# A change to a kernel

A Trainium2 kernel in raw Bass. Each change is traced through the code before it is run; then its result is given, and at the end why.

## The inputs

From the reference program:

~~~python
kernel_name = 'mk_decoder_preln_d4_seqx_r8_b63dd3'
~~~

The reference program's inputs, by name, type and shape:

~~~text
x: float32 [8, 128, 128]
ctx_1024: float32 [8, 128, 128]
mask_Bx1xSxS2_ik1: int32 [8, 1, 128, 128]
L0_attn_Wi: float32 [128, 128]
L0_attn_Wf: float32 [128, 128]
L0_attn_Wg: float32 [128, 128]
L0_attn_Wo: float32 [128, 128]
L0_attn_ni: float32 [128]
L0_attn_nf: float32 [128]
L0_attn_ng: float32 [128]
L0_attn_no: float32 [128]
L0_attn_nout: float32 [128]
L0_xattn_Wq: float32 [128, 128]
L0_xattn_Wk: float32 [128, 128]
L0_xattn_Wv: float32 [128, 128]
L0_xattn_Wo: float32 [128, 128]
L0_xattn_q_norm_w: float32 [8]
L0_xattn_k_norm_w: float32 [8]
L0_ffn_Wg: float32 [128, 8]
L0_ffn_bg: float32 [8]
L0_ffn_We: float32 [8, 128, 128]
L0_ffn_be: float32 [8, 128]
L1_attn_WQ: float32 [128, 128]
L1_attn_WK: float32 [128, 128]
L1_attn_WV: float32 [128, 128]
L1_attn_WO: float32 [128, 128]
L1_xattn_Wq: float32 [128, 128]
L1_xattn_bq: float32 [128]
L1_xattn_Wkv: float32 [128, 256]
L1_xattn_bkv: float32 [256]
L1_xattn_Wo: float32 [128, 128]
L1_xattn_bo: float32 [128]
L1_ffn_Wg: float32 [128, 6]
L1_ffn_bg: float32 [6]
L1_ffn_W1: float32 [6, 128, 256]
L1_ffn_b1: float32 [6, 256]
L1_ffn_W2: float32 [6, 256, 128]
L1_ffn_b2: float32 [6, 128]
L2_attn_Wq: float32 [128, 128]
L2_attn_Wk: float32 [128, 128]
L2_attn_Wv: float32 [128, 128]
L2_attn_Wo: float32 [128, 128]
L2_attn_omega: float32 [128, 64]
L2_attn_W1: float32 [128, 512]
L2_attn_b1: float32 [512]
L2_attn_W2: float32 [512, 128]
L2_attn_b2: float32 [128]
L2_attn_gamma: float32 [128]
L2_attn_beta: float32 [128]
L2_xattn_Wq: float32 [128, 128]
L2_xattn_bq: float32 [128]
L2_xattn_Wk: float32 [128, 128]
L2_xattn_bk: float32 [128]
L2_xattn_Wv: float32 [128, 128]
L2_xattn_bv: float32 [128]
L2_xattn_Wo: float32 [128, 128]
L2_xattn_bo: float32 [128]
L2_ffn_gate_w: float32 [16, 128]
L2_ffn_w_gate: float32 [16, 128, 64]
L2_ffn_w_up: float32 [16, 128, 64]
L2_ffn_w_down: float32 [16, 64, 128]
L2_ffn_sw_gate: float32 [128, 64]
L2_ffn_sw_up: float32 [128, 64]
L2_ffn_sw_down: float32 [64, 128]
L3_attn_W_KQV: float32 [384, 128]
L3_attn_W_O: float32 [128, 128]
L3_xattn_Wk: float32 [128, 128]
L3_xattn_Wv: float32 [128, 128]
L3_xattn_bv: float32 [128]
L3_xattn_Wq: float32 [128, 128]
L3_xattn_bq: float32 [128]
L3_xattn_Wo: float32 [128, 128]
L3_xattn_bo: float32 [128]
L3_ffn_routing_token: float32 [128]
L3_ffn_light_gamma: float32 [128]
L3_ffn_light_w1: float32 [128, 64]
L3_ffn_light_b1: float32 [64]
L3_ffn_light_w2: float32 [64, 128]
L3_ffn_light_b2: float32 [128]
L3_ffn_heavy_gamma: float32 [128]
L3_ffn_heavy_w1: float32 [128, 512]
L3_ffn_heavy_b1: float32 [512]
L3_ffn_heavy_w2: float32 [512, 128]
L3_ffn_heavy_b2: float32 [128]
~~~

## The kernel

This version passes the check below. Parts that the changes do not touch are left out, as marked.

~~~python
from contextlib import ExitStack
import numpy as np
import concourse.bass as bass
from concourse import mybir
F32 = mybir.dt.float32
BF16 = mybir.dt.bfloat16
I32 = mybir.dt.int32
ALU = mybir.AluOpType
ACT = mybir.ActivationFunctionType
AX = mybir.AxisListType
P = 128
B = 8
GB = 4
GROUPS = B // GB
W4 = GB * P
H = 16
HD = P // H
HG = 4
VW = 32
E0, E1, E2, K2 = 8, 6, 16, 8
HID1 = 256
HE2 = 64
MH, MD = 2, 64
MAGIC = 12582912.0
NEG = -1.0e30
LAYERS = ["pre", "L0a", "L0x", "L0f", "L1a", "L1x", "L1f", "L2a", "L2x", "L2f", "L3a", "L3x", "L3f"]
DESCENT = 50
ROUND = 6
PICKED = float(min(128 * 9 // 8, P))
STAGES = len(LAYERS) - 1
EVEN_FIRST = np.concatenate([np.arange(h * HD, (h + 1) * HD) for h in [*range(0, H, 2), *range(1, H, 2)]])
# ... lines 32 to 48 left out
ROWS = [("ni", P), ("nf", P), ("ng", P), ("nout", P), ("no", P), ("qn", HD), ("kn", HD), ("bg0", E0), ("bg1", E1),
        ("L1x_bv", P), ("L1x_bo", P), ("L2a_b2", P), ("L2x_bv", P), ("L2x_bo", P), ("L3x_bv", P), ("L3x_bo", P),
        ("L3f_lb2", P), ("L3f_hb2", P), ("L3f_rt", P)]
COLS = [("L1x_bq", 1), ("L1x_bk", 1), ("L2x_bq", 1), ("L2x_bk", 1), ("L3x_bq", 1), ("L1f_b1", 2 * E1),
        ("L2a_b1", 4), ("gamma", 1), ("beta", 1), ("L3f_lg", 1), ("L3f_lb1", 1), ("L3f_hg", 1), ("L3f_hb1", 4)]
CONSTS = [("ident", P), ("heads", HG), ("heads_x", HG), ("c0", HD), ("s0", HD), ("c3", HD), ("s3", HD), ("keepT", P), ("tri", E0 * E0), ("ident3", E2)]
BCONSTS = [("identb", P), ("causalb", P), ("alibi", H * P)]
def offsets(plan):
    at, out = 0, {}
    for name, n in plan:
        out[name] = (at, n)
        at += n
    return out, at
WPLAN = weight_plan()
WOFF, NW = offsets([x for v in WPLAN.values() for x in v])
ROFF, NR = offsets(ROWS)
COFF, NC = offsets(COLS)
KOFF, NK = offsets(CONSTS)
BOFF, NB = offsets(BCONSTS)
def weave(*programs):
    at = [next(p, None) for p in programs]
    while any(a is not None for a in at):
        i = min((a, i) for i, a in enumerate(at) if a is not None)[1]
        at[i] = next(programs[i], None)
def build(nc, x_d, ctx_d, mask_d, w_d, r_d, c_d, k_d, b_d, out_d, marks):
    stack = ExitStack()
    known = dict(marks)
    def sb(name, shape, dt=F32):
        return stack.enter_context(nc.sbuf_tensor(name, shape, dt))
# ... lines 78 to 104 left out
            def own(name, shape, dt=F32):
                return sb(f"{name}{g}", shape, dt)
# ... lines 107 to 144 left out
    ps = stack.enter_context(nc.psum_tensor("ps", [P, 8 * 512], F32))
    def banks_of(g):
        def bank(i, n=1):
            return ps[:, (4 * g + i) * 512:(4 * g + i + n) * 512]
        return bank
    all_banks = ps[:, :].rearrange("p (b c) -> p b c", c=512)
    def pair(g, half):
        return all_banks[:, 4 * g + 2 * half:4 * g + 2 * half + 2, :]
    def heads_of(pr2):
        return pr2.rearrange("p i (j k) -> p i j k", j=HG)
    def w(name, rows=P):
        at, n = WOFF[name]
        return wt[0:rows, at:at + n]
    def row(name, rows=P):
        at, n = ROFF[name]
        return rowt[0:rows, at:at + n]
    def col(name, i=0, rows=P):
        return colt[0:rows, COFF[name][0] + i:COFF[name][0] + i + 1]
    def const(name):
        at, n = KOFF[name]
        return kt[:, at:at + n]
    def four(t):
        return t.rearrange("p (b d) -> p b d", b=GB)
    ident = const("ident")
    def bconst(name):
        at, n = BOFF[name]
        return bt[:, at:at + n]
    identb = bconst("identb")
    causalb = bconst("causalb")
    alibi = bconst("alibi").rearrange("p (h k) -> p h k", k=P)
    loaded = {n: stack.enter_context(nc.semaphore(f"loaded_{n}"))
              for n in list(WPLAN) + ["rows", "consts", "alibi", "x0", "x1", "ctx0", "ctx1", "mask0", "mask1"]}
    stored = stack.enter_context(nc.semaphore("stored"))
    descent = stack.enter_context(nc.semaphore("descent_step"))
    semaphores = {f"pre_{e}": stack.enter_context(nc.semaphore(f"pre_{e}")) for e in ("tensor", "vector", "gpsimd")}
    semaphores |= {f"{l}_{e}{g}": stack.enter_context(nc.semaphore(f"{l}_{e}{g}"))
                   for l in LAYERS[1:] for e in ("tensor", "vector", "scalar", "gpsimd") for g in range(GROUPS)}
    class Steps:
        def __init__(self, who, group=None):
            self.who, self.group, self.count = who, group, {}
        def begin(self, layer):
            self.layer = layer
            self.sem = f"{layer}_{self.who}" + ("" if self.group is None else str(self.group))
        def step(self, name=None):
            n = self.count[self.sem] = self.count.get(self.sem, 0) + 1
            if name is not None:
                marks[self.group, f"{self.layer}.{name}"] = (self.sem, n)
            return semaphores[self.sem], 1
        def at(self, name, group=None):
            g = None if name.startswith("pre.") else self.group if group is None else group
            sem, n = known.get((g, name), ("pre_vector", 1))
            return semaphores[sem], n
        def last(self, back=0):
            return semaphores[self.sem], self.count[self.sem] - back
    def beat(turn, k=0):
        return 30 + 10 * turn + k
    BEHIND = {"L0f": 5.5, "L1x": 4.5, "L1f": 10.5, "L2x": 4.5, "L2f": 5.5, "L3x": 4.5}
    def ahead(n, l, k):
        return n - 1, (35 + k / 10 if l == "L2x" else beat(2 * GB + 1, k))
    SCALES = {l: (float(P if l == "L2x" else HD) ** -0.5,) * 2 for l in ("L0x", "L1a", "L2x", "L3a")}
    SCALES["L1x"] = (float(HD) ** -0.5, 0.5)
    UNITS = 2 * GB
    HH = H // 2
    LEAD = 3
    LAST_BIAS = {"L1x": "L1x_bo", "L2a": "L2a_b2", "L2x": "L2x_bo", "L3x": "L3x_bo", "L3f": "L3f_lb2"}
    def keys_of(t, b):
        return t.KT[:, b * P:(b + 1) * P].unsqueeze(1).to_broadcast([P, HG, P])
    def own_head(l):
        return const("heads_x" if l == "L1x" else "heads").unsqueeze(2).to_broadcast([P, HG, P])
# ... lines 214 to 216 left out
        def load_weights(l):
            at = WOFF[WPLAN[l][0][0]][0]
            n = sum(c for _, c in WPLAN[l])
            sp.dma_start(wt[:, at:at + n], w_d[:, at:at + n]).then_inc(loaded[l], 16)
# ... lines 221 to 242 left out
    def _(pool):
# ... lines 244 to 255 left out
        def program(g):
            s, t = Steps("gpsimd", g), tiles[g]
            def rsqrt(out, src, name):
                pool.wait_ge(*s.at(f"{s.layer}.{name}"))
                pool.tensor_tensor(out, src, negh[:, :], ALU.pow).then_inc(*s.step(name + "_r"))
            def spread_keys(n, l):
                first = 0 if l in ("L1x", "L2x") else 1
                for b in range(first, GB):
# ... lines 264 to 267 left out
                    if b == first:
                        pool.wait_ge(*s.at(f"{l}.KT"))
                        if l == "L0x":
                            for other in range(GROUPS):
                                pool.wait_ge(*s.at("L0x.qrot", other))
                        if first == 0:
                            pool.wait_ge(*s.at(f"{l}.xn"))
                    if b >= 2:
                        pool.wait_ge(*s.at(f"{l}.S{b - 2}"))
# ... lines 277 to 279 left out
            def add_bias(n, phase, l):
                if l in LAST_BIAS:
                    yield n, phase
                    pool.wait_ge(*s.at(f"{l}.xn"))
                    pool.tensor_tensor(t.x[:, :, :], t.x[:, :, :], row(LAST_BIAS[l]).unsqueeze(1).to_broadcast([P, GB, P]), ALU.add)\
                        .then_inc(*s.step("xb"))
            for n, l in enumerate(LAYERS[1:STAGES + 1]):
# ... lines 287 to 304 left out
                if l == "L0f":
                    for e in range(2, E0, 2):
                        yield n, 22 + 4 * e
                        pool.wait_ge(*s.at(f"L0f.x{e}.{GB - 1}"))
                        if e > 2:
                            pool.wait_ge(*s.last())
                        pool.tensor_tensor(t.hid[:, 0, :], t.hid[:, 0, :], t.hid[:, e // 2, :], ALU.add).then_inc(*s.step(f"sum{e}"))
                if l in ("L2f", "L3f"):
                    yield n, 2
# ... lines 314 to 317 left out
    def _(pe):
        def mm(out, lhsT, rhs, start=True, stop=True, **k):
            return pe.matmul(out, lhsT, rhs, start=start, stop=stop, **k)
# ... lines 321 to 323 left out
        def program(g):
            s, t, bank = Steps("tensor", g), tiles[g], banks_of(g)
            x, xn, xnT, ctxT, QT, KT, pr, PT, hid = t.x, t.xn, t.xnT, t.ctxT, t.QT, t.KT, t.pr, t.PT, t.hid
            def seq(bk, b):
                return bank(bk)[:, b * P:(b + 1) * P]
            def turn_rows(bk, src, name):
                for b in range(GB):
                    ins = pe.transpose(seq(bk, b), src[:, b, :], ident)
                ins.then_inc(*s.step(name))
            def project_rows(bk, srcT, weight, name):
                for b in range(GB):
                    ins = mm(seq(bk, b), srcT[:, b * P:(b + 1) * P], weight)
                ins.then_inc(*s.step(name))
            def project_cols(bk, srcT, weight, name):
                mm(bank(bk), weight, srcT[:, :]).then_inc(*s.step(name))
            def attend(n, l):
                def masked(b, r):
                    out = bank(r)
                    if l == "L1x":
                        mm(out, identb, alibi[:, HG * r:HG * r + HG, :], stop=False)
                    else:
                        mask = t.dmask[:, b, :] if l == "L2x" else causalb
                        mm(out, identb, mask.unsqueeze(1).to_broadcast([P, HG, P]), stop=False)
                def scores(b):
                    pe.wait_ge(*s.at(f"{l}.keys{b}"))
                    for i in range(GB):
                        r = 32 * i
                        ins = mm(bank(i), QT[r:r + 32, b * P:(b + 1) * P], t.KTm[r:r + 32, b % 2, :, :], start=False, tile_position=(r, 0))
                    ins.then_inc(*s.step(f"S{b}"))
                def turned(u):
                    pe.wait_ge(*s.at(f"{l}.sub{u}"))
                    for j in range(HH):
                        ins = pe.transpose(heads_of(pair(g, u % 2))[:, j // HG, j % HG, :], pr[:, (u % 2) * HH + j, :], ident)
                    ins.then_inc(*s.step(f"T{u}"))
                def weighted(u):
                    b, half = divmod(u, 2)
                    pe.wait_ge(*s.at(f"{l}.exp{u}"))
                    for j in range(HH):
                        at = 32 * (j % HG)
                        ins = mm(bank(2 * half)[at:at + 32, j // HG * P:(j // HG + 1) * P], t.vaug[:, b, HH * half + j, :], PT[:, half * HH + j, :],
                                 tile_position=(0, at))
                    ins.then_inc(*s.step(f"O{u}"))
                def back(b):
                    for i in range(GB):
                        ins = pe.transpose(seq((b + 1) % GB, i), t.ot[b][:, i * P:(i + 1) * P], ident)
                    ins.then_inc(*s.step(f"OR{b}"))
# ... lines 370 to 408 left out
                    yield n, beat(2 * GB + 1, 2)
                pe.wait_ge(*s.at(f"{l}.OT{UNITS - 1}"))
                back(1)
                back(GB - 1)
            def out_proj(n, l, weight):
                yield n, (beat(2 * GB - 1, 8) if g == 0 else 130)
                pe.wait_ge(*s.at(f"{l}.co{GB - 1}"))
                turn_rows(3 * g, t.co, "coTp")
                yield n, (beat(2 * GB + 1, 1) if g == 0 else 131)
                pe.wait_ge(*s.at(f"{l}.coT"))
                project_rows(3 - 3 * g, t.coT, weight, "y")
            def gates(bk, weight, n):
                for b in range(GB):
                    ins = mm(bank(bk)[:, b * n:(b + 1) * n], xnT[:, b * P:(b + 1) * P], weight)
                ins.then_inc(*s.step("lg"))
            def turn_keys():
                pe.wait_ge(*s.at("L0a.x"))
                pe.wait_ge(*s.at("L0x.krot"))
                turn_rows(1, t.td, "KTp")
            def turn_gates(n, l, k, phase):
                yield n, phase
                pe.wait_ge(*s.at(f"{l}.gw"))
                for b in range(GB):
                    ins = pe.transpose(bank(3)[0:k, b * P:(b + 1) * P], t.gw[:, b, 0:k], ident)
                ins.then_inc(*s.step("gwTp"))
            def gate_bias(n, l, k, bias, phase):
                yield n, phase
                pe.wait_ge(*s.at(f"{l}.gwT"))
                for b in range(GB):
                    ins = mm(seq(3, b), t.gwTT[0:k, b * P:(b + 1) * P], bias)
                ins.then_inc(*s.step("gb"))
            for n, l in enumerate(LAYERS[1:STAGES + 1]):
# ... lines 441 to 457 left out
                        for h in range(MH):
                            r = slice(MD * h, MD * h + MD)
                            ins = mm(seq(h, m), w(f"L2a_w{'qk'[m]}")[r, :], w("L2a_om")[r, :], tile_position=(MD * h, 0))
                    ins.then_inc(*s.step("zwp"))
                if l not in ("L0a", "L3f"):
                    yield n, (BEHIND[l] if g and l in BEHIND else 2)
                    pe.wait_ge(*s.at(f"{l}.xn"))
                    turn_rows(3, xn, "xnTp")
                if l == "L0a":
                    yield n, 2
                    pe.wait_ge(loaded[f"ctx{g}"], 16)
                    turn_rows(3, t.cin, "cTp")
                    yield n, 4
                    pe.wait_ge(*s.at("L0a.q3"))
                    pe.wait_ge(*s.at("L0a.q3a"))
# ... lines 473 to 488 left out
                    if g == GROUPS - 1:
                        yield n, 7
                        pe.wait_ge(*p.at("pre.gwn"))
                        pe.transpose(bank(3)[:, 0:E2], gwn[:, :], ident[0:E2, 0:E2]).then_inc(*p.step("gwTp"))
                    yield n, 12.5
                    pe.wait_ge(*s.at("L0a.ctxT"))
                    if g == 0:
                        pe.wait_ge(loaded["L0x"], 16)
                    pe.wait_ge(*s.at("L0a.ms1"))
                    project_rows(2, ctxT, w("L0x_wk"), "k")
# ... lines 499 to 509 left out
                if l in ("L0x", "L3a"):
# ... lines 511 to 514 left out
                        project_rows(1, xnT, w("L3a_wk"), "k")
                        project_rows(2, xnT, w("L3a_wv"), "v")
                    if l == "L0x" and g == 0:
                        yield n, 6
                        turn_keys()
                    yield n, 8
                    pe.wait_ge(*s.at(f"{l}.qrot"))
                    turn_rows(0, t.tc, "QTp")
                    if l == "L3a":
                        pe.wait_ge(*s.at("L3a.krot"))
                        turn_rows(1, t.td, "KTp")
                    elif g == GROUPS - 1:
                        turn_keys()
                    yield n, 20
                    yield from attend(n, l)
                    yield from out_proj(n, l, w(f"{l}_wo"))
                if l == "L1a":
                    yield n, 4
                    pe.wait_ge(*s.at("L1a.xnT"))
                    project_cols(0, xnT, w("L1a_wq"), "q")
                    project_cols(1, xnT, w("L1a_wk"), "k")
# ... lines 536 to 542 left out
                if l == "L0f":
                    yield n, 4
                    pe.wait_ge(*s.at("L0f.xnT"))
                    gates(3, w("L0f_wg"), E0)
                    for e in range(E0):
                        yield n, (5 if e < 3 else 10 + 4 * e)
                        if e >= 3:
                            pe.wait_ge(*s.at(f"L0f.x{e - 3}.{GB - 1}"))
                        for b in range(GB):
                            ins = mm(seq(e % 3, b), xnT[:, b * P:(b + 1) * P], w("L0f_we")[:, e * P:(e + 1) * P])
# ... lines 553 to 557 left out
                if l == "L1f":
                    yield n, 4
                    pe.wait_ge(*s.at("L1f.xnT"))
                    gates(3, w("L1f_wg"), E1)
                    def hidden(e):
                        for c in range(2):
                            k = 2 * e + c
                            if k >= 2:
                                pe.wait_ge(*s.at(f"L1f.h{k - 2}"))
                            mm(bank(c), w("L1f_w1")[:, k * P:(k + 1) * P], xnT[:, :]).then_inc(*s.step(f"a{k}"))
                    yield n, 10
                    hidden(0)
                    for e in range(E1):
# ... lines 571 to 576 left out
                        yield n, 22 + 4 * e
                        pe.wait_ge(*s.at(f"L1f.h{2 * e + 1}"))
                        if e:
                            pe.wait_ge(*s.at(f"L1f.x{e - 1}.{GB - 1}"))
                        for b in range(GB):
                            for c in range(2):
# ... lines 583 to 585 left out
                if l == "L2a":
                    def features(m, b):
                        return bank(2 * m, 2)[:, MH * b * P:MH * (b + 1) * P]
# ... lines 589 to 613 left out
                    for h in range(MH):
                        pe.wait_ge(*s.at(f"L2a.Am{h}"))
                        for b in range(GB):
                            ins = mm(bank(h)[:, b * (MD + 1):(b + 1) * (MD + 1)], pr[:, GB * h + b, :], t.vv[:, b, h, :])
                        ins.then_inc(*s.step(f"O{h}"))
                    yield n, (22, 24.5)[g]
                    pe.wait_ge(*s.at("L2a.co3"))
                    turn_rows(2, t.co, "coTp")
                    yield n, (22.7, 26)[g]
                    pe.wait_ge(*s.at("L2a.coT"))
                    project_rows(3, t.coT, w("L2a_wo"), "y")
                    yield n, (25, 30)[g]
                    pe.wait_ge(*s.at("L2a.hn"))
                    turn_rows(2, t.tc, "hTp")
                    yield n, (28, 34)[g]
                    pe.wait_ge(*s.at("L2a.hT"))
# ... lines 630 to 637 left out
                if l == "L2f":
                    yield n, 4
                    pe.wait_ge(*s.at("L2f.xnT"))
                    gates(3, gwT[:, :], E2)
                    def gate_up(c):
                        if c:
                            pe.wait_ge(*s.at(f"L2f.mul{c - 1}"))
                        r = P if c < 8 else HE2
                        mm(bank(0)[0:r, :], w("L2f_wg")[:, c * P:(c + 1) * P] if c < 8 else w("L2f_sg"), xnT[:, :]).then_inc(*s.step(f"g{c}"))
                        mm(bank(1)[0:r, :], w("L2f_wu")[:, c * P:(c + 1) * P] if c < 8 else w("L2f_su"), xnT[:, :]).then_inc(*s.step(f"u{c}"))
                    for c in range(LEAD):
                        yield n, 5 + 4 * c
                        gate_up(c)
                    yield n, 16
                    pe.wait_ge(*s.at("L2f.gws"))
                    gwsTp = bank(2).bitcast(BF16)
                    for b in range(GB):
                        ins = pe.transpose(gwsTp[0:3 * E2, b * P:(b + 1) * P], t.gws[:, b, :, :].rearrange("p s e -> p (s e)"), identb)
                    ins.then_inc(*s.step("gwsTp"))
                    yield n, 18
                    pe.wait_ge(*s.at("L2f.gwsT"))
                    for c in range(10):
                        yield n, 20 + 4 * c
                        if c < 8:
                            if c:
                                pe.wait_ge(*s.at(f"L2f.act{c - 1}"))
                            mm(bank(2), pairs[:, c * P:(c + 1) * P], t.gwsT[:, :]).then_inc(*s.step(f"spread{c}"))
                        if c >= 1:
                            d = c - 1
                            r = P if d < 8 else HE2
                            pe.wait_ge(*s.at(f"L2f.act{d}" if d < 8 else "L2f.mul8"))
                            for b in range(GB):
                                ins = mm(seq(3, b), hid[0:r, d % 4, b * P:(b + 1) * P],
# ... lines 671 to 675 left out
                if l == "L3x":
                    yield n, 4
                    pe.wait_ge(*s.at("L3x.xnT"))
                    project_cols(0, xnT, w("L3x_wq"), "q")
                    yield n, 6
                    pe.wait_ge(*s.at("L3x.QT"))
                    pe.wait_ge(*s.at("L3x.KT"))
                    for b in range(GB):
                        ins = mm(seq(3, b), QT[:, b * P:(b + 1) * P], KT[:, b * P:(b + 1) * P])
                    ins.then_inc(*s.step("S"))
                    yield n, 10
                    pe.wait_ge(*s.at("L3x.p"))
                    turn_rows(0, pr, "Tp")
                    yield n, 12
                    pe.wait_ge(*s.at("L3x.V"))
                    pe.wait_ge(*s.at("L3x.PT"))
                    for b in range(GB):
                        ins = mm(seq(1, b), t.tc[:, b, :], PT[:, b, :])
                    ins.then_inc(*s.step("O"))
                    yield n, 14
                    pe.wait_ge(*s.at("L3x.coT"))
                    project_rows(2, t.coT, w("L3x_wo"), "y")
                if l == "L3f":
                    if g == GROUPS - 1:
                        yield n, 3
                        pe.wait_ge(*s.at("L3f.rs", 0))
                        pe.wait_ge(*s.at("L3f.rs"))
                        pe.transpose(bank(2)[0:B, 0:P], rt_s[:, :], ident).then_inc(*s.step("sT"))
                    yield n, 4
                    pe.wait_ge(*s.at("L3f.xr"))
# ... lines 706 to 725 left out
                    for b in range(GB):
                        if g == GROUPS - 1 and b == 2:
                            pe.wait_ge(*s.at("L3f.f"))
                            pe.transpose(banks_of(0)(3)[:, 0:B], rt_e[:, :], ident[0:B, 0:B]).then_inc(*s.step("fT"))
                        for c in range(4):
                            ins = mm(seq(2, b), hid[:, c, b * P:(b + 1) * P], w("L3f_hw2")[:, c * P:(c + 1) * P], start=False,
# ... lines 732 to 735 left out
    def _(act):
# ... lines 737 to 740 left out
        def program(g):
            s, t, bank = Steps("scalar", g), tiles[g], banks_of(g)
            QT, KT, pr, PT, hid, tc = t.QT, t.KT, t.pr, t.PT, t.hid, t.tc
            def read(out, src, need, name):
                act.wait_ge(*s.at(f"{s.layer}.{need}"))
                act.activation(out, src, ACT.Copy).then_inc(*s.step(name))
            def rounded(k, name):
                act.wait_ge(*s.at(f"L0a.{name}_s"))
                for i in range(k - k // 3, k):
                    act.activation(t.ta[:, i, :], t.ta[:, i, :], ACT.Identity, scale=t.s12b[:, i:i + 1], bias=magic[:, 0:1]).then_inc(*s.step(name + "a"))
            def logarithm(m, need):
                part = slice(m * GB * H, (m + 1) * GB * H)
                act.wait_ge(*s.at(need))
                act.activation(t.y2[:, part], t.v2[:, part], ACT.Ln, bias=tiny[:, 0:1], scale=1.0 / HD).then_inc(*s.step("log"))
            def inverse_root(m, name):
                part = slice(m * GB * H, (m + 1) * GB * H)
                act.wait_ge(*s.last())
                act.activation(t.y2[:, part], t.y2[:, part], ACT.Exp, scale=-0.5).then_inc(*s.step(name))
            def values():
                act.wait_ge(*s.at(f"{s.layer}.v"))
                V = bank(2).rearrange("p (b h d) -> p b h d", b=GB, h=H)
                act.activation(t.vaug[:, :, :, 0:HD], V, ACT.Copy).then_inc(*s.step("vaug"))
            def attend(n, l):
                def exponentials(u):
                    half = u % 2
                    act.wait_ge(*s.at(f"{l}.T{u}"))
                    if u >= 2:
                        act.wait_ge(*s.at(f"{l}.O{u - 2}"))
                    act.activation(PT[:, half * HH:(half + 1) * HH, :].rearrange("p (i j) k -> p i j k", i=2), heads_of(pair(g, half)),
                                   ACT.Exp, scale=SCALES[l][half]).then_inc(*s.step(f"exp{u}"))
                def weighted_out(u):
                    b, half = divmod(u, 2)
                    read(t.ot[b][:, 2 * half * P:2 * (half + 1) * P], bank(2 * half)[:, 0:2 * P], f"O{u}", f"OT{u}")
                for b in range(GB):
                    turn = 2 * b + g
                    yield n, beat(turn - 1, 5)
                    exponentials(2 * b)
                    yield n, beat(turn, 0)
                    exponentials(2 * b + 1)
                    weighted_out(2 * b)
                    weighted_out(2 * b + 1)
                yield n, (beat(2 * GB - 1, 8) if g == 0 else 130)
                read(t.coT[:, :], bank(3 * g), "coTp", "coT")
            for n, l in enumerate(LAYERS[1:STAGES + 1]):
# ... lines 785 to 802 left out
                if l == "L2a" and g == 0:
                    yield n, 0.5
                    act.wait_ge(*s.at("L2a.zwp"))
                    act.activation(zw[:, :].rearrange("p (m h k) -> p m h k", m=2, h=MH),
                                   bank(0, MH).rearrange("p (h c) -> p h c", h=MH)[:, :, 0:2 * P].rearrange("p h (m k) -> p m h k", m=2), ACT.Copy, scale=float(MD) ** -0.25).then_inc(*s.step("zw"))
                yield n, ((7.85 if l == "L1f" else BEHIND[l]) if g and l in BEHIND else 2)
                if l not in ("L0a", "L3f"):
                    read(t.xnT[:, :], bank(3), "xnTp", "xnT")
                if l == "L0a":
# ... lines 812 to 820 left out
                    for b in range(GB):
                        act.activation(tc[:, b, :], bank(1)[:, b * P:(b + 1) * P], ACT.Exp, scale=t.ndeq[:, b:b + 1]).then_inc(*s.step("ef"))
                    yield n, 8
                    act.wait_ge(*s.at("L0a.u"))
                    act.activation(t.tb, four(bank(0)), ACT.Square).then_inc(*s.step("i2"))
                    act.activation(t.ta[:, GB:2 * GB, :], t.td[:, :, :], ACT.Square).then_inc(*s.step("u2"))
                    yield n, 9
# ... lines 828 to 830 left out
                    act.wait_ge(*s.last())
                    act.activation(tc[:, :, :], tc[:, :, :], ACT.Exp, scale=-float(P)).then_inc(*s.step("f128"))
                    yield n, 12.5
                    act.wait_ge(*s.at("L0a.k"))
                    act.activation(t.ta[:, GB:2 * GB, :], four(bank(2)), ACT.Square).then_inc(*s.step("ksq"))
                    read(t.td[:, :, :], four(bank(2)), "k", "kraw")
                    yield n, 13
# ... lines 838 to 973 left out
    def _(dve):
        def wide(v, n=P):
            return v.unsqueeze(2).to_broadcast([P, v.shape[1], n])
        def over(v, n=GB):
            return v.unsqueeze(1).to_broadcast([P, n, v.shape[1]])
# ... lines 979 to 1016 left out
        def program(g):
# ... lines 1018 to 1020 left out
            def variance(src, eps, name):
                for b in range(GB):
                    dve.bn_stats(t.st[:, b, :], src[:, b, :]).then_inc(*s.step())
                for b in range(GB):
                    dve.wait_ge(*s.last(GB - 1))
                    dve.bn_aggr(t.mv[:, b, :], t.st[:, b, :]).then_inc(*s.step())
                dve.wait_ge(*s.last())
                dve.tensor_scalar(t.ve[:, :], t.mv[:, :, 1], eps, None, ALU.add).then_inc(*s.step(name))
            def square_norm(mul, add, op):
                dve.wait_ge(*s.at(f"{s.layer}.var_r"))
                dve.tensor_tensor(s4[:, 0:GB], t.rs[:, :], t.rs[:, :], ALU.mult).then_inc(*s.step())
                dve.wait_ge(*s.last())
                dve.tensor_tensor(s4[:, 0:GB], s4[:, 0:GB], t.mv[:, :, 1], ALU.mult).then_inc(*s.step())
                dve.wait_ge(*s.last())
                dve.tensor_scalar(s4[:, 0:GB], s4[:, 0:GB], mul, add, ALU.mult, op).then_inc(*s.step("ms"))
            def squares(src):
                for b in range(GB):
                    dve.scalar_tensor_tensor(tb[:, b, :], src[:, b, :], 1.0, src[:, b, :], ALU.mult, ALU.mult,
                                             accum_out=s4[:, b:b + 1]).then_inc(*s.step())
                dve.wait_ge(*s.last())
            def mean_square(src, eps, name):
                squares(src)
                dve.tensor_scalar(s4[:, 0:GB], s4[:, 0:GB], 1.0 / P, eps, ALU.mult, ALU.add).then_inc(*s.step(name))
            def by_rms(dst, src, weight=None):
                for b in range(GB):
                    if weight is None:
                        dve.tensor_scalar(dst[:, b, :], src[:, b, :], s4b[:, b:b + 1], None, ALU.mult).then_inc(*s.step())
                    else:
                        dve.scalar_tensor_tensor(dst[:, b, :], src[:, b, :], s4b[:, b:b + 1], row(weight), ALU.mult, ALU.mult).then_inc(*s.step())
                dve.wait_ge(*s.last())
            def rounded(k, name):
                for i in range(k - k // 3):
                    dve.tensor_scalar(ta[:, i, :], ta[:, i, :], s12b[:, i:i + 1], MAGIC, ALU.mult, ALU.add).then_inc(*s.step(name))
            def scale_of(k, factor, name):
                dve.wait_ge(*s.last())
                dve.tensor_scalar(s12[:, 0:k], s12[:, 0:k], 1e-5, None, ALU.max).then_inc(*s.step())
                dve.wait_ge(*s.last())
                dve.reciprocal(s12b[:, 0:k], s12[:, 0:k]).then_inc(*s.step())
                dve.wait_ge(*s.last())
                every = s12b[:, 0:k].rearrange("p (j b) -> p j b", b=GB)
                dve.scalar_tensor_tensor(every, every, 127.0, over(factor, k // GB), ALU.mult, ALU.mult).then_inc(*s.step(name + "_s"))
                dve.wait_ge(*s.last())
                rounded(k, name)
            def mean_of_heads(m, name):
                part = t.v2[:, m * GB * H:(m + 1) * GB * H]
                dve.tensor_reduce(part, ta[:, m * GB:m * GB + GB, :].rearrange("p b (h d) -> p (b h) d", h=H), AX.X, ALU.add).then_inc(*s.step(name))
            def rotate(v, cos, sin, out, name, swap):
                h = GB * H
                tmp = ta[:, 8:12, :].rearrange("p b (h d) -> p (b h) d", h=H)
                o = out[:, :, :].rearrange("p b (h d) -> p (b h) d", h=H)
                dve.tensor_tensor(o, v, cos.unsqueeze(1).to_broadcast([P, h, HD]), ALU.mult).then_inc(*s.step())
                one, two = (slice(0, HD // 2), slice(HD // 2, HD)) if swap == "half" else (slice(0, HD, 2), slice(1, HD, 2))
                for a, b in ((one, two), (two, one)):
                    dve.tensor_tensor(tmp[:, :, a], v[:, :, b], sin[:, a].unsqueeze(1).to_broadcast([P, h, HD // 2]), ALU.mult).then_inc(*s.step())
                dve.wait_ge(*s.last())
                dve.tensor_tensor(out[:, :, :], out[:, :, :], ta[:, 8:12, :], ALU.add).then_inc(*s.step(name))
                dve.wait_ge(*s.last())
            def first_keys(l):
                dve.wait_ge(*s.at(f"{l}.KT"))
                dve.tensor_tensor(t.KTm[:, 0, :, :], keys_of(t, 0), own_head(l), ALU.mult).then_inc(*s.step("keys0"))
            def attend(n, l):
                def normal():
                    dve.wait_ge(*s.at(f"{l}.OR1"))
                    O = all_banks[:, 4 * g + 1:4 * g + GB, :].rearrange("p b (h d) -> p b h d", h=H)
                    dve.reciprocal(t.rc3[:, :, :], O[:, :, :, HD]).then_inc(*s.step())
                    dve.wait_ge(*s.last())
                    dve.tensor_tensor(t.co[:, 0:GB - 1, :].rearrange("p b (h d) -> p b h d", h=H), O[:, :, :, 0:HD],
                                      t.rc3[:, :, :].unsqueeze(3).to_broadcast([P, GB - 1, H, HD]), ALU.mult).then_inc(*s.step(f"co{GB - 2}"))
                def normal_last():
                    dve.wait_ge(*s.at(f"{l}.OR{GB - 1}"))
                    O = bank(0).rearrange("p (h d) -> p h d", h=H)
                    dve.reciprocal(t.rc[:, :], O[:, :, HD]).then_inc(*s.step())
                    dve.wait_ge(*s.last())
                    dve.tensor_tensor(t.co[:, GB - 1, :].rearrange("p (h d) -> p h d", h=H), O[:, :, 0:HD],
                                      wide(t.rc[:, :], HD), ALU.mult).then_inc(*s.step(f"co{GB - 1}"))
                if l in ("L1a", "L3a"):
                    yield n, 19
                    first_keys(l)
                if l in ("L1x", "L2x"):
                    yield (ahead(n, l, 6) if g == 0 and l in BEHIND else (n, 3))
                    dve.wait_ge(*s.at(f"{l}.v"))
                    dve.tensor_tensor(t.vaug[:, :, :, 0:HD], bank(2).rearrange("p (b h d) -> p b h d", b=GB, h=H),
                                      row(f"{l}_bv").rearrange("p (h d) -> p h d", h=H).unsqueeze(1).to_broadcast([P, GB, H, HD]), ALU.add)\
                       .then_inc(*s.step("vaug"))
                for u in range(UNITS):
                    b, half = divmod(u, 2)
                    yield n, beat(2 * b + g, 1 + half)
                    S, top = heads_of(pair(g, half)), t.mx[:, half, :].rearrange("p (i j) -> p i j", i=2)
                    dve.wait_ge(*s.at(f"{l}.S{b}"))
                    dve.tensor_reduce(top, S, AX.X, ALU.max).then_inc(*s.step())
                    if u >= 2:
                        dve.wait_ge(*s.at(f"{l}.T{u - 2}"))
                    dve.wait_ge(*s.last())
                    dve.tensor_tensor(pr[:, half * HH:(half + 1) * HH, :].rearrange("p (i j) k -> p i j k", i=2), S,
                                      top.unsqueeze(3).to_broadcast([P, 2, HG, P]), ALU.subtract).then_inc(*s.step(f"sub{u}"))
                yield n, beat(2 * GB + (-1, 1)[g], 3)
                normal()
                yield n, beat(2 * GB + (-1, 1)[g], 4)
                normal_last()
            def add(n, l, bk, need="y", name="x", phase=200):
                yield n, phase
                dve.wait_ge(*s.at(f"{l}.{need}"))
                if l in LAST_BIAS:
                    dve.wait_ge(*s.at(f"{l}.xb"))
                dve.tensor_tensor(x[:, :, :], four(bank(bk)), x[:, :, :], ALU.add).then_inc(*s.step(name))
                dve.wait_ge(*s.last())
            def top2(n, l, k, bias):
                yield n, 6
                dve.wait_ge(*s.at(f"{l}.lg"))
                L = lg[:, :, 0:k]
# ... lines 1131 to 1160 left out
            def mix(n, l, experts, banks, phase):
                for e in experts:
# ... lines 1163 to 1168 left out
                    if e == experts[len(experts) // 2 - 1]:
                        yield n, phase(e) + 1
                        dve.wait_ge(*s.last())
                        dve.wait_ge(*s.at(f"{l}.gb"))
                        dve.tensor_tensor(x[:, :, :], four(bank(3)), x[:, :, :], ALU.add).then_inc(*s.step())
                        dve.wait_ge(*s.last())
                dve.wait_ge(*s.last())
                if l == "L0f":
                    yield n, 199
                    dve.wait_ge(*s.at(f"L0f.sum{E0 - 2}"))
                    dve.tensor_tensor(x[:, :, :], four(t.hid[:, 0, :]), x[:, :, :], ALU.add).then_inc(*s.step())
                    dve.wait_ge(*s.last())
            for n, l in enumerate(LAYERS[1:STAGES + 1]):
                s.begin(l)
                early = g == 0 and l in BEHIND
                yield (ahead(n, l, 1) if early else (n, 0))
                if l == "L0a":
                    dve.wait_ge(loaded[f"x{g}"], 16)
                variance(x, 1e-5, "var")
                yield (ahead(n, l, 5) if early else (n, 1))
                dve.wait_ge(*s.at(f"{l}.var_r"))
                for b in range(GB):
                    dve.tensor_scalar(xn[:, b, :], x[:, b, :], t.mv[:, b, 0:1], t.rs[:, b:b + 1], ALU.subtract, ALU.mult).then_inc(*s.step("xn"))
                if l == "L0a":
                    yield n, 2
# ... lines 1194 to 1197 left out
                    for j, nm in enumerate(("ni", "nf", "ng")):
                        dve.tensor_tensor(ta[:, j * GB:(j + 1) * GB, :], xn[:, :, :], over(row(nm)), ALU.mult).then_inc(*s.step())
                    dve.wait_ge(*s.last())
                    dve.tensor_reduce(s12[:, 0:12], ta, AX.X, ALU.max, apply_absolute_value=True).then_inc(*s.step())
# ... lines 1202 to 1221 left out
                    I = four(bank(0))
# ... lines 1223 to 1246 left out
                    def variance_of(total, eps, name):
                        dve.wait_ge(*s.last())
                        dve.tensor_tensor(var, f, f, ALU.mult).then_inc(*s.step())
                        dve.wait_ge(*s.last())
                        dve.scalar_tensor_tensor(var, var, 1.0 / P, total, ALU.mult, ALU.mult).then_inc(*s.step())
                        dve.wait_ge(*s.last())
                        dve.tensor_scalar(var, var, eps, None, ALU.add).then_inc(*s.step(name))
# ... lines 1254 to 1285 left out
                    def rotate_keys():
                        raw = ta[:, GB:2 * GB, :].rearrange("p b (h d) -> p (b h) d", h=H)
                        dve.wait_ge(*s.at("L0x.kroot"))
                        dve.tensor_tensor(raw, td[:, :, :].rearrange("p b (h d) -> p (b h) d", h=H),
                                          wide(t.y2[:, GB * H:2 * GB * H], HD), ALU.mult).then_inc(*s.step())
                        dve.wait_ge(*s.last())
                        rotate(raw, cw[1][:, :], sw[1][:, :], td, "krot", "half")
# ... lines 1293 to 1323 left out
                if l == "L2a":
                    def feature(m):
                        dve.wait_ge(*s.at(f"L2a.ze{m}"))
                        dve.tensor_scalar(pr[:, 8 * m:8 * m + 8, :], pr[:, 8 * m:8 * m + 8, :], float(P) ** -0.5, 1e-6, ALU.mult, ALU.add).then_inc(*s.step(f"phi{m}"))
                    for m in range(2):
                        yield n, 7 + 2 * g + m + (1 if g == 1 and m == 1 else 0)
                        dve.wait_ge(*s.at(f"L2a.z{m}"))
                        Z = bank(2 * m, 2).rearrange("p (h k) -> p h k", k=P)
# ... lines 1332 to 1344 left out
                    O = bank(0, MH).rearrange("p (h c) -> p h c", h=MH)[:, :, 0:GB * (MD + 1)].rearrange("p h (b d) -> p h b d", b=GB)
# ... lines 1346 to 1370 left out
                    def times_up(c):
                        r = P if c < 8 else HE2
                        dve.wait_ge(*s.at(f"L2f.silu{c}"))
                        dve.wait_ge(*s.at(f"L2f.u{c}"))
                        if c >= 4:
                            dve.wait_ge(*s.at(f"L2f.down{c - 4}"))
                        dve.tensor_tensor(hid[0:r, c % 4, :], bank(1)[0:r, :], hid[0:r, 4 + c % 2, :], ALU.mult)\
                           .then_inc(*s.step(f"mul{c}"))
# ... lines 1379 to 1417 left out
                if l == "L3x":
# ... lines 1419 to 1423 left out
                    S = four(bank(3))
                    dve.tensor_reduce(s4[:, 0:GB], S, AX.X, ALU.max).then_inc(*s.step())
                    dve.wait_ge(*s.last())
                    dve.tensor_tensor(pr[:, 0:GB, :], S, wide(s4[:, 0:GB]), ALU.subtract).then_inc(*s.step("sub"))
# ... lines 1428 to 1481 left out
def constants():
    f = np.float32
    k = np.zeros((P, NK), f)
    def put(name, v):
        k[:, KOFF[name][0]:KOFF[name][0] + KOFF[name][1]] = v
# ... lines 1487 to 1506 left out
    put("tri", np.tile((e[None, :] < e[:, None]).astype(f).reshape(1, -1), (P, 1)))
    bf = mybir.dt.np(BF16)
    kb = np.zeros((P, NB), bf)
    def putb(name, v):
        kb[:, BOFF[name][0]:BOFF[name][0] + BOFF[name][1]] = v
# ... lines 1512 to 1521 left out
    def put(name, v):
        at, n = WOFF[name]
        w[0:v.shape[0], at:at + n] = v
# ... lines 1525 to 1573 left out
        at, n = COFF[name]
# ... lines 1575 to 1577 left out
def kernel(**inputs):
# ... lines 1579 to 1585 left out
    marks = {}
    for _ in range(2):
        nc = _bacc.Bacc("TRN2", target_bir_lowering=False, num_devices=1)
        args = [nc.dram_tensor("in_" + n, v.shape, mybir.dt.from_np(v.dtype), kind="ExternalInput").ap() for n, v in arrays.items()]
        out = nc.dram_tensor("out_0", (B, P, P), F32, kind="ExternalOutput").ap()
# ... lines 1591 to 1594 left out
~~~

## The check

Each version is built for the chip and then run in the instruction-level simulator with its race detector on. The run must end, and the outputs must be finite and agree with the reference within bounds. A version can fail by a data race, a semaphore race, a deadlock, NaN or inf, wrong values, a read of memory that it has not written, or a refusal by the build. The simulator fills memory that was never written with NaN and refuses most reads of bytes that still belong to an earlier tile.

## Change 1, to the kernel above

~~~diff
--- before.py
+++ after.py
@@ -334,6 +334,12 @@
                 for b in range(GB):
                     ins = mm(seq(bk, b), srcT[:, b * P:(b + 1) * P], weight)
                 ins.then_inc(*s.step(name))
+            def filler(k, out):
+                for _ in range(k):
+                    mm(out, identb, identb.unsqueeze(1).to_broadcast([P, HG, P]))
+            def filler_behind(name, k, out, group=None):
+                pe.wait_ge(*s.at(name, group))
+                filler(k, out)
             def project_cols(bk, srcT, weight, name):
                 mm(bank(bk), weight, srcT[:, :]).then_inc(*s.step(name))
             def attend(n, l):
@@ -352,13 +358,18 @@
                     ins.then_inc(*s.step(f"S{b}"))
                 def turned(u):
                     pe.wait_ge(*s.at(f"{l}.sub{u}"))
-                    for j in range(HH):
-                        ins = pe.transpose(heads_of(pair(g, u % 2))[:, j // HG, j % HG, :], pr[:, (u % 2) * HH + j, :], ident)
-                    ins.then_inc(*s.step(f"T{u}"))
+                    for i in range(2):
+                        for j in range(HG):
+                            ins = pe.transpose(heads_of(pair(g, u % 2))[:, i, j, :], pr[:, (u % 2) * HH + HG * i + j, :], ident)
+                        if i or u % 2:
+                            ins.then_inc(*s.step(f"T{u}.{i}"))
                 def weighted(u):
                     b, half = divmod(u, 2)
-                    pe.wait_ge(*s.at(f"{l}.exp{u}"))
                     for j in range(HH):
+                        if half and j == 0:
+                            pe.wait_ge(*s.at(f"{l}.exp{u}.0"))
+                        if j == half * HG:
+                            pe.wait_ge(*s.at(f"{l}.exp{u}.1"))
                         at = 32 * (j % HG)
                         ins = mm(bank(2 * half)[at:at + 32, j // HG * P:(j // HG + 1) * P], t.vaug[:, b, HH * half + j, :], PT[:, half * HH + j, :],
                                  tile_position=(0, at))
@@ -412,9 +423,13 @@
                 back(GB - 1)
             def out_proj(n, l, weight):
                 yield n, (beat(2 * GB - 1, 8) if g == 0 else 130)
+                if g == GROUPS - 1:
+                    filler(8 if LAYERS[n + 2] in ("L0f", "L1f", "L2f") else 3, banks_of(0)(0))
                 pe.wait_ge(*s.at(f"{l}.co{GB - 1}"))
                 turn_rows(3 * g, t.co, "coTp")
                 yield n, (beat(2 * GB + 1, 1) if g == 0 else 131)
+                if g == GROUPS - 1:
+                    filler(2, banks_of(0)(0))
                 pe.wait_ge(*s.at(f"{l}.coT"))
                 project_rows(3 - 3 * g, t.coT, weight, "y")
             def gates(bk, weight, n):
@@ -461,8 +476,14 @@
                     ins.then_inc(*s.step("zwp"))
                 if l not in ("L0a", "L3f"):
                     yield n, (BEHIND[l] if g and l in BEHIND else 2)
+                    if g == 0 and l in ("L0x", "L1a", "L2a", "L3a"):
+                        filler_behind(f"{LAYERS[n]}.x", 5, bank(3))
+                        filler_behind(f"{l}.var", 4, bank(3))
+                        filler_behind(f"{l}.var_r", 4, bank(3))
                     pe.wait_ge(*s.at(f"{l}.xn"))
                     turn_rows(3, xn, "xnTp")
+                    if l in ("L0f", "L1f", "L2f", "L3x"):
+                        filler(2, bank(0))
                 if l == "L0a":
                     yield n, 2
                     pe.wait_ge(loaded[f"ctx{g}"], 16)
@@ -518,12 +539,19 @@
                         yield n, 6
                         turn_keys()
                     yield n, 8
+                    if l == "L0x":
+                        if g == 0:
+                            filler_behind("L0x.qv", 5, bank(3))
+                            filler_behind("L0x.qraw", 5, bank(3))
+                        else:
+                            filler(5, bank(3))
                     pe.wait_ge(*s.at(f"{l}.qrot"))
                     turn_rows(0, t.tc, "QTp")
                     if l == "L3a":
                         pe.wait_ge(*s.at("L3a.krot"))
                         turn_rows(1, t.td, "KTp")
                     elif g == GROUPS - 1:
+                        filler(6, bank(3))
                         turn_keys()
                     yield n, 20
                     yield from attend(n, l)
@@ -617,9 +645,12 @@
                             ins = mm(bank(h)[:, b * (MD + 1):(b + 1) * (MD + 1)], pr[:, GB * h + b, :], t.vv[:, b, h, :])
                         ins.then_inc(*s.step(f"O{h}"))
                     yield n, (22, 24.5)[g]
+                    if g:
+                        filler(4, bank(3))
                     pe.wait_ge(*s.at("L2a.co3"))
                     turn_rows(2, t.co, "coTp")
                     yield n, (22.7, 26)[g]
+                    filler(2, bank(3))
                     pe.wait_ge(*s.at("L2a.coT"))
                     project_rows(3, t.coT, w("L2a_wo"), "y")
                     yield n, (25, 30)[g]
@@ -647,6 +678,8 @@
                         mm(bank(1)[0:r, :], w("L2f_wu")[:, c * P:(c + 1) * P] if c < 8 else w("L2f_su"), xnT[:, :]).then_inc(*s.step(f"u{c}"))
                     for c in range(LEAD):
                         yield n, 5 + 4 * c
+                        if c == 2 and g == 0:
+                            filler(7, bank(2))
                         gate_up(c)
                     yield n, 16
                     pe.wait_ge(*s.at("L2f.gws"))
@@ -684,6 +717,9 @@
                         ins = mm(seq(3, b), QT[:, b * P:(b + 1) * P], KT[:, b * P:(b + 1) * P])
                     ins.then_inc(*s.step("S"))
                     yield n, 10
+                    if g == 0:
+                        filler_behind("L3x.sub", 4, bank(0))
+                        filler_behind("L3x.exp", 4, bank(0))
                     pe.wait_ge(*s.at("L3x.p"))
                     turn_rows(0, pr, "Tp")
                     yield n, 12
@@ -696,6 +732,13 @@
                     pe.wait_ge(*s.at("L3x.coT"))
                     project_rows(2, t.coT, w("L3x_wo"), "y")
                 if l == "L3f":
+                    if g == 0:
+                        yield n, 2
+                        filler_behind("L3x.x", 4, bank(3))
+                        filler_behind("L3f.var", 5, bank(3))
+                        filler_behind("L3f.var_r", 5, bank(3))
+                        filler_behind("L3f.xn", 5, bank(3))
+                        filler_behind("L3f.ms", 5, bank(3))
                     if g == GROUPS - 1:
                         yield n, 3
                         pe.wait_ge(*s.at("L3f.rs", 0))
@@ -763,11 +806,16 @@
             def attend(n, l):
                 def exponentials(u):
                     half = u % 2
-                    act.wait_ge(*s.at(f"{l}.T{u}"))
+                    P2, T2 = PT[:, half * HH:(half + 1) * HH, :].rearrange("p (i j) k -> p i j k", i=2), heads_of(pair(g, half))
                     if u >= 2:
                         act.wait_ge(*s.at(f"{l}.O{u - 2}"))
-                    act.activation(PT[:, half * HH:(half + 1) * HH, :].rearrange("p (i j) k -> p i j k", i=2), heads_of(pair(g, half)),
-                                   ACT.Exp, scale=SCALES[l][half]).then_inc(*s.step(f"exp{u}"))
+                    if half == 0:
+                        act.wait_ge(*s.at(f"{l}.T{u}.1"))
+                        act.activation(P2, T2, ACT.Exp, scale=SCALES[l][half]).then_inc(*s.step(f"exp{u}.1"))
+                    else:
+                        for i in range(2):
+                            act.wait_ge(*s.at(f"{l}.T{u}.{i}"))
+                            act.activation(P2[:, i, :, :], T2[:, i, :, :], ACT.Exp, scale=SCALES[l][half]).then_inc(*s.step(f"exp{u}.{i}"))
                 def weighted_out(u):
                     b, half = divmod(u, 2)
                     read(t.ot[b][:, 2 * half * P:2 * (half + 1) * P], bank(2 * half)[:, 0:2 * P], f"O{u}", f"OT{u}")
@@ -1109,7 +1157,7 @@
                     dve.wait_ge(*s.at(f"{l}.S{b}"))
                     dve.tensor_reduce(top, S, AX.X, ALU.max).then_inc(*s.step())
                     if u >= 2:
-                        dve.wait_ge(*s.at(f"{l}.T{u - 2}"))
+                        dve.wait_ge(*s.at(f"{l}.T{u - 2}.1"))
                     dve.wait_ge(*s.last())
                     dve.tensor_tensor(pr[:, half * HH:(half + 1) * HH, :].rearrange("p (i j) k -> p i j k", i=2), S,
                                       top.unsqueeze(3).to_broadcast([P, 2, HG, P]), ALU.subtract).then_inc(*s.step(f"sub{u}"))
@@ -1173,10 +1221,12 @@
                         dve.tensor_tensor(x[:, :, :], four(bank(3)), x[:, :, :], ALU.add).then_inc(*s.step())
                         dve.wait_ge(*s.last())
                 dve.wait_ge(*s.last())
+                if l == "L1f":
+                    marks[g, "L1f.x"] = marks[g, f"L1f.x{E1 - 1}.{GB - 1}"]
                 if l == "L0f":
                     yield n, 199
                     dve.wait_ge(*s.at(f"L0f.sum{E0 - 2}"))
-                    dve.tensor_tensor(x[:, :, :], four(t.hid[:, 0, :]), x[:, :, :], ALU.add).then_inc(*s.step())
+                    dve.tensor_tensor(x[:, :, :], four(t.hid[:, 0, :]), x[:, :, :], ALU.add).then_inc(*s.step("x"))
                     dve.wait_ge(*s.last())
             for n, l in enumerate(LAYERS[1:STAGES + 1]):
                 s.begin(l)
~~~

### Trace

1. The diff, hunk by hunk.
 - `filler` and `filler_behind`: PE matmuls of `identb` by broadcast `identb`, [128, 512] fp32, one bank, no increment.
 - `turned`: one `T{u}` becomes `T{u}.0` (odd u only) and `T{u}.1`.
 - `weighted`: waits on `exp{u}.0` and `exp{u}.1`.
 - `out_proj`: group 1 fills group 0's bank 0, 3 or 8 times, then 2.
 - Layer start: group 0 fills bank 3 behind the previous `x`, `var`, `var_r`; both groups fill bank 0 twice after `xnTp` in L0f, L1f, L2f, L3x.
 - L0x: bank 3 fillers at phase 8. L2a: bank 3. L2f: bank 2. L3x: bank 0. L3f: bank 3.
 - ACT `exponentials`: odd u is split by bank.
 - DVE waits on `T{u-2}.1`; marks `L1f.x` and `L0f.x` are added.

2. Is the filler operand legal? lhsT is bf16 [128,128], rhs is bf16 [128,4,128], and out is 512 fp32, exactly one 2 KiB bank. The mask matmul `mm(out, identb, mask.unsqueeze(1).to_broadcast([P, HG, P]), stop=False)` has the same form, and 512 output columns is the limit the Trainium skill states for one matmul.

3. Transposes, u=0: i=0 writes bank 0 with no increment, i=1 writes bank 1 and increments `T0.1`. For u=1, bank 2 gives `T1.0` and bank 3 gives `T1.1`. ACT for u=0 waits `T0.1`, then reads both banks. The Trainium skill says matmuls start and complete in program order, so `T0.1` covers the unsignalled bank 0 transposes. At u=7 the two marks exist likewise.

4. Does splitting exp collide in PSUM? For u=1, ACT reads bank 2 after `T1.0` while PE may still transpose into bank 3: different banks. `weighted(1)` at j=0 waits `exp1.0`, then writes bank 2 for j=0..3; ACT may be reading bank 3 for `exp1.1`. At j=4 it waits `exp1.1` and again writes bank 2, columns 128 to 255. `PT[:, 8 + j]` for j<4 is exactly `P2[:, 0]`. For half 0, `j == half * HG` is j=0, so `exp0.1` is awaited before bank 0 is overwritten. No overlap.

5. Are reused SBUF bytes still guarded? ACT for u=2 waits `O0` before writing the first PT half, as before; only the order of the two waits moved. DVE waits `T{u-2}.1`, the last of eight transposes reading that half of `pr`. The middle trip u=4 waits `T2.1` and `O2`, both defined. A left-out user of the plain names `T{u}` or `exp{u}` would fall back to `("pre_vector", 1)`; none is printed, and the rest of PE's attend is left out.

6. Group 1's filler in group 0's bank 0 at phase 130. Group 0's last uses: DVE `normal_last` reads bank 0, closed by PE's wait on `co3`; `coTp` fills bank 0 and ACT reads it as `coT`; PE waits `coT` at phase 121 before projecting y into bank 3. Phase 121 precedes 130 in the weave, so PE has passed both. The next layer's printed group 0 PE work starts at (n+1, 2). Printed DVE ahead-work reads bank 2. Ahead projections of L1x or L3x keys are not printed; `LAYERS[n + 2]` is in range for L3a.

7. Layer-start fillers in bank 3, group 0. L0x waits `L0a.x`, a mark `turn_keys` already uses. L1a waits `L0f.x`, now on the final add after the pool sums. L2a waits `L1f.x`, aliased to `x5.3`; the bank 3 `gb` add comes at the middle expert and DVE passes `s.last()` after it, so `x5.3` is later. L3a waits `L2f.x`; the add helper's default name is "x", though the L2f call is left out. Each of these waits precedes `xn`, which PE needed here anyway, so there is no new cycle.

8. Could the alias raise a missing key? PE waits on `L1f.x{e - 1}.{GB - 1}`, so the per-expert names are formed that way. The alias runs after mix has looped over all its experts; the naming lines are left out, but `gb` is added once per mix call, which suits a single call with e=5 last.

9. `filler(2, bank(0))` after `xnTp`. Group 0: bank 0 held `coTp`, closed by the `coT` wait. Group 1: bank 0 held y (`3 - 3 * g` = 0), read by the add producing `x`; `xn` follows `x` on DVE with `dve.wait_ge(*s.last())`, and PE waited `xn`. Later bank 0 writes wait `xnT` and come after on PE. Whether L3x keys ever sit in bank 0 is not printed.

10. L0x phase 8 in bank 3: `xnTp` was there and ACT moved it to `xnT`; the q path's PE wait is left out, but q is a product of `xnT`. Attend, with its masks, starts only at phase 20. `qv` and `qraw` are set in unprinted lines.

11. Does `identb` arrive in time? The first use moves from the L0x masks (after phase 20) to (L0x, 2). The `bt` load and PE's wait for it are in left-out lines. If PE's wait stood inside attend, the early fillers could race with the DMA. This cannot be settled from the printed code.

12. L2a: `for h in range(MH): pe.wait_ge(*s.at(f"L2a.Am{h}"))` precedes both fillers, and bank 3's next use is y after `coT`; the scores' banks are left out. L2f: bank 2 is first used for `gwsTp` at 16, after the filler at 13. L3x: bank 0 held q, and PE waited `L3x.QT`; `Tp` follows `p`. L3f: bank 3 held S, read before `sub` and hence before `L3x.x`. `xn` and `ms` of group 0 need only DVE and pool work, not later PE work.

13. Do fillers spoil values? Each starts with `start=True`, clearing the bits of one whole bank. No accumulation is open there: masks either begin later or are already closed by their scores matmuls, and L2f's down sums use bank 3, not 2. The next real write overwrites.

14. Weighing: no printed line yields a fault. The riskiest printed access is group 1's write to group 0's bank 0, closed by `pe.wait_ge(*s.at(f"{l}.coT"))` at phase 121. What remains open is the load wait for `identb` (a possible data race if late) and the unseen bank use. The forecast is a pass.

Verdict before the run: it passes the check (chance of passing: 69 in 100).

### Result

The version passed the check. It also gave the right result on a Trainium2 chip.

## Why change 1 passed

A near version failed with a data race:

~~~text
PsumBankConflict: PSUM bank conflict (core 0): Activation READ(ps) and the earlier PE WRITE(ps) both use PSUM bank 0, partitions 0-31, and nothing orders them: the earlier instruction is PE instruction #160 and engine Activation is only synchronized with PE instructions through #156.
Prior Instruction I-484 :  PE Matmult wait:S[L0x_scalar0]>=9 out=[dt.float32@ps_set:[[4096, 128], [1, 512]]] in=[dt.bfloat16@bt_set+128:[[2304, 128], [0, 4], [1, 128]], dt.bfloat16@bt_set:[[2304, 128], [1, 128]]] start_tensor_calc=True stop_tensor_calc=False tile_size=(128, 128) tile_position=(0, 0) 
[cut]
~~~

From that version to this one:

~~~diff
--- before.py
+++ after.py
@@ -807,9 +807,14 @@
                 def exponentials(u):
                     half = u % 2
-                    act.wait_ge(*s.at(f"{l}.T{u}"))
+                    P2, T2 = PT[:, half * HH:(half + 1) * HH, :].rearrange("p (i j) k -> p i j k", i=2), heads_of(pair(g, half))
                     if u >= 2:
                         act.wait_ge(*s.at(f"{l}.O{u - 2}"))
-                    act.activation(PT[:, half * HH:(half + 1) * HH, :].rearrange("p (i j) k -> p i j k", i=2), heads_of(pair(g, half)),
-                                   ACT.Exp, scale=SCALES[l][half]).then_inc(*s.step(f"exp{u}"))
+                    if half == 0:
+                        act.wait_ge(*s.at(f"{l}.T{u}.1"))
+                        act.activation(P2, T2, ACT.Exp, scale=SCALES[l][half]).then_inc(*s.step(f"exp{u}.1"))
+                    else:
+                        for i in range(2):
+                            act.wait_ge(*s.at(f"{l}.T{u}.{i}"))
+                            act.activation(P2[:, i, :, :], T2[:, i, :, :], ACT.Exp, scale=SCALES[l][half]).then_inc(*s.step(f"exp{u}.{i}"))
                 def weighted_out(u):
                     b, half = divmod(u, 2)
~~~

The weak point is the renaming in `turned`. PE now marks `T{u}.{i}` and no longer marks `T{u}`, and `Steps.at` accepts an unknown name: `known.get((g, name), ("pre_vector", 1))`. A consumer still using the old name builds, but it waits on an unrelated semaphore. That rule comes from the code.

The new ACT lines keep the order. For even u, `act.wait_ge(*s.at(f"{l}.T{u}.1"))` covers both banks, because matmuls complete in program order (the Trainium skill, TensorE). For odd u each bank's read waits for its own `T{u}.{i}`. The marks `exp{u}.1` and `exp{u}.{i}` also give `weighted` names that exist.

The near version differed only here. It kept `act.wait_ge(*s.at(f"{l}.T{u}"))`, so ACT waited for none of unit `u`'s transposes. The message shows the result: an Activation read of bank 0 with PE's earlier write #160 unordered, since ACT was synchronized only through #156. The PE write reads `bt_set+128` with `stop_tensor_calc=False`, which matches an L0x causal mask matmul. The message does not name the ACT instruction; the first exponential is the likely one. The Trainium skill (PSUM) says two engines on one bank and quadrant at once raise an error; the near version's effect on a chip is not run.

The trace in hindsight. Steps 3 to 5 decided it: they match each `T{u}.{i}` and `exp{u}.{i}` to its waiters, and step 5 states the `("pre_vector", 1)` fallback that the near version fell into. Step 14 named the write to group 0's bank 0 as the riskiest access; the near run points to ACT's transposed-score read instead. 

The result settles, for the check, the load of `identb` (step 11), the key behind the `L1f.x` alias (step 8), and the unseen bank uses left open in steps 6, 9, 10 and 12. Steps 6 to 12 rested partly on left-out lines.

To carry over. When a change renames or splits a semaphore mark, and the lookup falls back silently to a default, match every waiter's name on every engine against the names now recorded.
